# A change to a kernel

A Trainium2 kernel in raw Bass. Each change is traced through the code before it is run; then its result is given, and at the end why.

## The inputs

The reference program's inputs, by name, type and shape:

~~~text
x: float32 [2, 128, 64, 64]
L0_conv_qkv_w: float32 [2, 384, 128]
L0_conv_qkv_b: float32 [2, 384]
L0_conv_rpb: float32 [2, 4, 13, 13]
L0_conv_proj_w: float32 [2, 128, 128]
L0_conv_proj_b: float32 [2, 128]
L0_conv_ln_g: float32 [128]
L0_conv_ln_b: float32 [128]
L1_conv_w_qkv: float32 [384, 128]
L1_conv_w_kernel: float32 [36, 96]
L1_conv_b_kernel: float32 [36]
L1_conv_w_proj: float32 [128, 128]
L1_conv_alpha: float32 []
L1_conv_beta: float32 []
L2_attn_Wq: float32 [128, 128]
L2_attn_bq: float32 [128]
L2_attn_Wk: float32 [128, 128]
L2_attn_bk: float32 [128]
L2_attn_Wv: float32 [128, 128]
L2_attn_bv: float32 [128]
L2_ffn_sigma: float32 [16]
L2_ffn_phi: float32 [4096, 16]
L2_ffn_M_u: float32 [4, 3, 128, 128]
L2_ffn_M_phi_plus: float32 [4, 16, 128, 128]
L2_ffn_M_phi_minus: float32 [4, 16, 128, 128]
L2_ffn_log_weights: float32 [4]
L2_ffn_gumbel: float32 [4]
L3_attn_Wq: float32 [128, 128]
L3_attn_Wk: float32 [128, 128]
L3_attn_Wv: float32 [128, 128]
L3_ffn_router_w: float32 [128, 8]
L3_ffn_router_b: float32 [8]
L3_ffn_expert_w: float32 [8, 128, 128]
L3_ffn_expert_b: float32 [8, 128]
~~~

## The kernel

This version passes the check below. Parts that the changes do not touch are left out, as marked.

~~~python
from contextlib import ExitStack, contextmanager
import numpy as np
import concourse.bass as bass
from concourse import mybir
F32 = mybir.dt.float32
F32R = mybir.dt.float32r
ALU = mybir.AluOpType
ACT = mybir.ActivationFunctionType
AX = mybir.AxisListType
ds = bass.ds
B, C, H, W = 2, 128, 64, 64
L = H * W
N = B * L
CH = 512
NCH = L // CH
TPC = CH // 128
# ... lines 17 to 34 left out
BIG = 1.0e30
# ... lines 36 to 47 left out
    def block(self):
        with self.nc.Block() as block:
            yield block
        self.nc.all_engine_barrier(sems_to_clear=self.own)
def allocator(nc, ctx, tag):
    sb = lambda n, s, dtype=F32: ctx.enter_context(nc.sbuf_tensor(n + tag, s, dtype))
    pb = lambda n, s: ctx.enter_context(nc.psum_tensor(n + tag, s, F32))
    return sb, pb
def product(e, out, left, right, start, stop):
    (lh, ll), (rh, rl) = left, right
    e.matmul(out, lh, rl, start=start, stop=False)
    e.matmul(out, ll, rh, start=False, stop=False)
    return e.matmul(out, lh, rh, start=False, stop=stop)
def load_and_group_norm(nc, T, first):
    X, Y = T["X"], T["Y"]
    with ExitStack() as ctx:
        sb, pb = allocator(nc, ctx, "_0" if first else "_1")
# ... lines 65 to 70 left out
        ps = pb("gn_ps", [128, CH])
        S = Stage(nc, ctx, [("x_loaded", B * NCH // 2), "const_loaded", "stats_done", "aggr_done", "sq_done", "mom_done",
                            "grp_in_psum", "grp_done", "gvar_a", "gvar_b", "sd_done", "rstd_done"])
        with S.block() as block:
            @block.sync
            def _(e):
                if first:
                    for b in range(B):
                        for c in range(NCH // 2):
                            e.dma_start(X[:, b * L + c * 1024:b * L + (c + 1) * 1024],
                                        T["x"][b, :, c * 1024:(c + 1) * 1024]).then_inc(S["x_loaded"][b * NCH // 2 + c], 16)
                    for piece in S["x_loaded"]:
                        e.wait_ge(piece, 16)
# ... lines 84 to 93 left out
            def _(e):
                if first:
                    e.wait_ge(S["const_loaded"], 48)
                e.wait_ge(S["mom_done"], 1)
                e.matmul(ps[:, 0:2 * B], T["gmat"][:, :], mom[:, :, :].rearrange("p b m -> p (b m)"),
                         start=True, stop=True).then_inc(S["grp_in_psum"], 1)
# ... lines 100 to 135 left out
def neighbourhood_attention(nc, T):
    X, Y = T["X"], T["Y"]
    Yrows = Y[:, :].rearrange("p (r c) -> p r c", c=W)
    scale = -float(HD) ** -0.5
# ... lines 140 to 143 left out
    UNITS = SUB // 4
    PER = 2 * BANDS
    PASSES = [(layer, b) for layer in range(2) for b in range(B)]
    G = PER * len(PASSES)
    STEPS = 3 * NCH
    NQ, NS, NP, NV = 3, 3, 2, 4
    RUN = (WIN - 1) * RC + WIN
    PARTS = 4
    PROWS = H // PARTS
# ... lines 153 to 160 left out
        sb, pb = allocator(nc, ctx, "_na")
# ... lines 162 to 180 left out
        s_sb = [sb(f"na_s{i}", [128, UNITS, NK]) for i in range(NS)]
        nmax = sb("na_nmax", [128, NS, UNITS])
        p_sb = [sb(f"na_p{i}", [128, UNITS, NK]) for i in range(NP)]
        pt_sb = [sb(f"na_pt{i}", [128, UNITS, 128]) for i in range(2)]
# ... lines 185 to 188 left out
        o_sb = [sb(f"na_o{i}", [128, 256]) for i in range(2)]
        psS = [pb(f"na_psS{i}", [128, CH]) for i in range(2)]
        psT, psKV = pb("na_psT", [128, CH]), pb("na_psKV", [128, CH])
        psO = pb("na_psO", [128, 2, CH])
# ... lines 193 to 195 left out
        S = Stage(nc, ctx, [("x_loaded", B * NCH // 2), "const_loaded", "stats_done", "aggr_done", "sq_done", "mom_done",
                            "grp_in_psum", "grp_done", "gvar_a", "gvar_b", "sd_done", "rstd_done", ("normed", B),
                            "w_loaded", "mask_loaded", ("bias_loaded", 2), "pick_zero", "pick_done", "row_head_done", "fold_done",
                            "bq_done", "table_in_psum", "tables_done",
                            "k_in_psum", "v_in_psum", "q_in_psum", "k_out", "v_out", "q_out", ("v_stored", 2),
                            ("v_grouped", PARTS), ("v_loaded", NV), "q_masked", "s_in_psum", "s_biased", "s_max", "s_shifted", "p_done",
# ... lines 202 to 329 left out
                def project(j):
                    e.wait_ge(S["ot_copied"], 2 * (j + 1))
                    if j >= 1:
                        e.wait_ge(S["y_written"], j)
                    layer, at = PASSES[j // BANDS][0], j % 2 * 256
                    e.matmul(psP[:, at:at + 256], wp[layer], o_sb[j % 2][:, :], start=True, stop=True)\
                        .then_inc(S["proj_in_psum"], 1)
# ... lines 337 to 411 left out
                def exponentials(g):
                    e.wait_ge(S["s_shifted"], g + 1)
                    if g >= NP:
                        e.wait_ge(S["pt_in_psum"], g - NP + 1)
                    e.activation(p_sb[g % NP][:, :, :], s_sb[g % NS][:, :, :], ACT.Exp, scale=-1.0).then_inc(S["p_done"], 1)
                def copy_turned(g):
                    e.wait_ge(S["pt_in_psum"], g + 1)
                    if g >= 2:
                        e.wait_ge(S["o_in_psum"], g - 1)
                    e.activation(pt_sb[g % 2][0:NK, :, :].rearrange("p u q -> p (u q)"), psT[0:NK, :], ACT.Copy)\
                        .then_inc(S["pt_copied"], 1)
# ... lines 423 to 628 left out
def layer_norm_channels(nc, T, src, dst, tag, affine=None):
    X, NT = T["X"], L // 128
# ... lines 631 to 634 left out
        sb, pb = allocator(nc, ctx, "_" + tag)
# ... lines 636 to 638 left out
        rows = [sb(f"ln_rows{b}", [128, 128], F32R) for b in range(B)]
# ... lines 640 to 643 left out
        S = Stage(nc, ctx, ["c_in_psum", "squared", "centred", "v_summed", "sd_done", "rstd_done", "rows_high",
                            "rows_done", "r_in_psum", "scaled", "z_done"])
# ... lines 646 to 721 left out
        sb, _ = allocator(nc, ctx, "_l0")
        gain, bias = sb("ln_g", [128, 1]), sb("ln_b", [128, 1])
        S = Stage(nc, ctx, ["ln_loaded"])
        with S.block() as block:
            @block.sync
            def _(e):
                e.dma_start(gain[:, :], T["ln_g"].unsqueeze(1)).then_inc(S["ln_loaded"], 16)
                e.dma_start(bias[:, :], T["ln_b"].unsqueeze(1)).then_inc(S["ln_loaded"], 16)
                e.wait_ge(S["ln_loaded"], 32)
        layer_norm_channels(nc, T, T["Y"], None, "l0", affine=(gain, bias))
def conv_attention(nc, T):
    X, Y = T["X"], T["Y"]
    KH = K2 * HEADS
# ... lines 735 to 738 left out
    with ExitStack() as ctx:
        sb, pb = allocator(nc, ctx, "_c3")
# ... lines 741 to 793 left out
                def _(e):
                    e.wait_ge(P["w_turned"], 1)
                    e.activation(w_turned[:, :, :], ps_w[:, :, :], ACT.Copy).then_inc(P["w_turned_copied"], 1)
                    for c in range(NC2):
                        e.wait_ge(P["k_in_psum3"], c + 1)
                        e.activation(shifted(Kp, c, 4), grid(ps[0][c % 3]), ACT.Copy).then_inc(P["k_out3"], 1)
# ... lines 800 to 817 left out
                    e.tensor_scalar(alpha_ident[:, :], T["ident"][:, :], alpha[:, 0:1], None, ALU.mult)
# ... lines 819 to 824 left out
                        e.tensor_copy(compact[:, i * 3 * HEADS:(i + 1) * 3 * HEADS], T["ident"][:, 32 * i:32 * i + 3 * HEADS])
# ... lines 826 to 830 left out
        mx, sm, ri = (sb(n, [128, TPC, HEADS]) for n in ("c3_mx", "c3_sm", "c3_ri"))
# ... lines 832 to 840 left out
        scored = lambda c, k: c * 3 + k % 3 + 1
# ... lines 842 to 844 left out
        S = Stage(nc, ctx, ["q_in_psum3", "q_copied3", "prod_p", "prod_d", "scored", "l_copied", "lt_in_psum", "max_done",
                            "sub_done", "exp_done", "sum_done", "ri_done", "attn_done", "w_in_psum", "w_high", "w_split",
                            "spread", "m_done", "acc_done", "proj_in_psum3", "x_added"])
        steps = range(-2, NC2)
        inside = lambda c: 0 <= c < NC2
        NQ = len(parts)
# ... lines 851 to 867 left out
                def turn(c):
                    e.wait_ge(S["l_copied"], c + 1)
                    if c >= 1:
                        e.wait_ge(S["sub_done"], c)
                    for j in range(TPC):
                        mm = e.matmul(psLt[:, j * 128:j * 128 + KH], logits[:, j * 128:(j + 1) * 128], compact[:, :], start=True, stop=True)
                    mm.then_inc(S["lt_in_psum"], 1)
# ... lines 875 to 892 left out
                def project(c, h):
                    e.wait_ge(S["acc_done"], summed(c, parts[h][-1]))
                    if c >= 1 and h == 0:
                        e.wait_ge(S["x_added"], c)
                    e.matmul(psP[:, :], wproj[:, :], acc[h][:, :], start=(h == 0), stop=(h == NQ - 1)).then_inc(S["proj_in_psum3"], 1)
# ... lines 898 to 936 left out
                def exponentials(c):
                    e.wait_ge(S["sub_done"], c + 1)
                    e.activation(ex[:, :, :], ex[:, :, :], ACT.Exp).then_inc(S["exp_done"], 1)
# ... lines 940 to 991 left out
                def add(c):
                    e.wait_ge(S["proj_in_psum3"], NQ * (c + 1))
                    e.tensor_tensor(X[:, cols(c)], psP[:, :], X[:, cols(c)], ALU.add).then_inc(S["x_added"], 1)
# ... lines 995 to 1037 left out
def linear_attention(nc, T):
    X, Y = T["X"], T["Y"]
    with ExitStack() as ctx:
        sb, pb = allocator(nc, ctx, "_la")
        w, bias = sb("la_w", [128, 3, 128]), sb("la_b", [128, 3])
# ... lines 1043 to 1045 left out
        kvp, kv, bqkv = sb("la_kvp", [128, NCH]), sb("la_kv", [128, 1]), sb("la_bqkv", [128, 1])
# ... lines 1047 to 1052 left out
            def _(e):
                e.dma_start(w[:, :, :], T["la_w"]).then_inc(S0["la_loaded"], 16)
                e.dma_start(bias[:, :], T["la_b"]).then_inc(S0["la_loaded"], 16)
                e.wait_ge(S0["la_loaded"], 32)
        S = Stage(nc, ctx, ["k_in_psum_l", "v_in_psum_l", "k_copied", "kv_done", "kv_summed", "bqkv_done",
                            "q_in_psum_l", "q_scaled", "q_added"])
# ... lines 1059 to 1101 left out
                def _(e):
                    for c in range(NCH):
                        e.wait_ge(S["q_scaled"], c + 1)
                        e.tensor_tensor(X[:, cols(c)], X[:, cols(c)], t_sb[c % 2][:, :], ALU.add).then_inc(S["q_added"], 1)
# ... lines 1106 to 1109 left out
        sb, _ = allocator(nc, ctx, "_mix")
# ... lines 1111 to 1117 left out
        S = Stage(nc, ctx, ["small_loaded", ("mat_loaded", 4), "mu_loaded", "chain", "sig_done", "acc_step",
                            "both_done", "high_done", "split_done"])
# ... lines 1120 to 1213 left out
def spectral_inputs(nc, T, G):
    PC = 2048
    with ExitStack() as ctx:
        sb, pb = allocator(nc, ctx, "_fwd")
# ... lines 1218 to 1222 left out
        ps = [pb(f"fw_ps{i}", [128, CH]) for i in range(4)]
        NP = B * 128 * R // PC
        S = Stage(nc, ctx, ["u_stored", ("u_loaded", 4), "fwd_loaded", "phi_loaded", "f_in_psum", "f_copied",
                            ("piece_stored", NP), "filt_stored"])
# ... lines 1227 to 1285 left out
def spectral_slots(nc, T, G):
    KC, KN = 4, NF // 4
    PER = 4 * KC
    NPV = 5
    HALF = R // 2
    with ExitStack() as ctx:
        sb, pb = allocator(nc, ctx, "_slot")
        u_raw = [sb(f"sl_u{i}", [128, B, 2 * R]) for i in range(2)]
        f_raw = [sb(f"sl_f{i}", [128, NF, 2, R]) for i in range(2)]
        u_in = [[sb(f"sl_u{p}{i}", [128, B, 128], F32R) for p in "hl"] for i in range(2)]
        f_in = [[sb(f"sl_f{p}{kc}", [128, CH], F32R) for p in "hl"] for kc in range(KC)]
        v = [[sb(f"sl_v{p}{kc}", [128, KN, CH], F32R) for p in "hl"] for kc in range(KC)]
        y_sb = [sb(f"sl_y{i}", [128, B * 128]) for i in range(2)]
        o_sb = [sb(f"sl_o{i}", [128, B * 128]) for i in range(2)]
# ... lines 1300 to 1302 left out
        S = Stage(nc, ctx, [("slot_loaded", 2), "u_turned", "u_high", "u_split", "f_high", "f_split", "v_in_psum_s", "v_high",
                            "v_split", "mixed_s", "y_out", "y_turned", "y_copied", ("y_stored", 2)])
# ... lines 1305 to 1308 left out
        bank = lambda n: psV[n % NPV][:, :].rearrange("p (k q c) -> p k q c", k=KN, q=2)
        with S.block() as block:
# ... lines 1311 to 1353 left out
            def _(e):
# ... lines 1355 to 1388 left out
                def turn_outputs(u):
                    e.wait_ge(S["y_out"], u + 1)
                    for b in range(B):
                        tr = e.transpose(psY[u % 2][:, 256 + b * 128:256 + (b + 1) * 128], y_sb[u % 2][:, b * 128:(b + 1) * 128],
# ... lines 1393 to 1409 left out
            def _(e):
                def high(u, kc):
                    if u >= 1:
                        e.wait_ge(S["mixed_s"], KC * (u - 1) + kc + 1)
                    for q in range(4):
                        n = PER * u + 4 * kc + q
                        e.wait_ge(S["v_in_psum_s"], n + 1)
                        e.activation(v_out(0, kc, q), bank(n), ACT.Copy).then_inc(S["v_high"], 1)
                def inputs(u):
# ... lines 1419 to 1421 left out
                    e.activation(u_in[u % 2][0][:, :, :], psU[:, :, :], ACT.Copy).then_inc(S["u_high"], 1)
# ... lines 1423 to 1442 left out
            def _(e):
                def low(u, kc):
                    for q in range(4):
                        n = PER * u + 4 * kc + q
                        e.wait_ge(S["v_high"], n + 1)
                        e.tensor_tensor(v_out(1, kc, q), bank(n), v_out(0, kc, q), ALU.subtract).then_inc(S["v_split"], 1)
                def inputs(u):
                    e.wait_ge(S["u_high"], u + 1)
                    high, rest = (t[:, :, :] for t in u_in[u % 2])
                    e.tensor_tensor(rest, psU[:, :, :], high, ALU.subtract).then_inc(S["u_split"], 1)
                def outputs(u):
# ... lines 1454 to 1456 left out
                    e.tensor_copy(o_sb[u % 2][:, :], psY[u % 2][:, 256:512]).then_inc(S["y_copied"], 1)
# ... lines 1458 to 1470 left out
def spectral_inverse(nc, T):
    PC, NP = 2048, 8
    with ExitStack() as ctx:
        sb, pb = allocator(nc, ctx, "_inv")
# ... lines 1475 to 1477 left out
        ps = [pb(f"iv_ps{i}", [128, CH]) for i in range(4)]
        S = Stage(nc, ctx, ["inv_loaded", ("yh_loaded", NP), "i_in_psum", "i_act", "i_dve", ("o_stored", NP)])
        with S.block() as block:
# ... lines 1481 to 1493 left out
            def _(e):
                e.dma_start(inv[:, :], T["c_inv"]).then_inc(S["inv_loaded"], 16)
                for n in range(0, 4 * NP, 2):
# ... lines 1497 to 1500 left out
                    e.activation(out[p % 2][:, c * CH:(c + 1) * CH], ps[n % 4][0:NB, :], ACT.Copy).then_inc(S["i_act"], 1)
            @block.vector
            def _(e):
                for n in range(1, 4 * NP, 2):
                    e.wait_ge(S["i_in_psum"], n + 1)
                    p, c = divmod(n, 4)
                    if p >= 2 and c == 1:
                        e.wait_ge(S["o_stored"][p - 2], 16)
                    e.tensor_copy(out[p % 2][:, c * CH:(c + 1) * CH], ps[n % 4][0:NB, :]).then_inc(S["i_dve"], 1)
# ... lines 1510 to 1520 left out
def autoregressive(nc, T, G):
    X = T["X"]
    with ExitStack() as ctx:
        _, pb = allocator(nc, ctx, "_ar")
        ps = [pb(f"ar_ps{i}", [128, CH]) for i in range(2)]
        S = Stage(nc, ctx, ["ar_in_psum", "ar_added"])
        with nc.Fori(0, B) as b:
            with S.block() as block:
                @block.tensor
                def _(e):
                    for c in range(NCH):
                        if c >= 2:
                            e.wait_ge(S["ar_added"], c - 1)
                        for i in range(3):
                            mm = e.matmul(ps[c % 2][:, :], G["Mu"][:, i, :],
                                          G["U"][:, :, :].rearrange("p b c -> p (b c)")[:, ds(b * UL + UPAD + c * CH - i, CH)],
                                          start=(i == 0), stop=(i == 2))
                        mm.then_inc(S["ar_in_psum"], 1)
                @block.vector
                def _(e):
                    for c in range(NCH):
                        e.wait_ge(S["ar_in_psum"], c + 1)
                        x = X[:, ds(b * L + c * CH, CH)]
                        e.scalar_tensor_tensor(x, ps[c % 2][:, :], G["keep"][:, c:c + 1], x, ALU.mult, ALU.add)\
                            .then_inc(S["ar_added"], 1)
def spectral_output(nc, T, G):
    X = T["X"]
    with ExitStack() as ctx:
        sb, pb = allocator(nc, ctx, "_so")
        o_in = [sb(f"so_o{i}", [128, TPC, 128]) for i in range(NCH)]
        ps = [pb(f"so_ps{i}", [128, CH]) for i in range(2)]
        S = Stage(nc, ctx, [("seq_loaded", NCH), "so_in_psum", "so_added"])
        with nc.Fori(0, B) as b:
            with S.block() as block:
                @block.sync
                def _(e):
                    seq = T["y_seq"].rearrange("t (b c) -> t b c", b=B)
                    for c in range(NCH):
                        src = seq[c * CH:(c + 1) * CH, ds(b, 1), :].rearrange("(j p) b c -> p (j b) c", p=128)
                        e.dma_start(o_in[c][:, :, :], src).then_inc(S["seq_loaded"][c], 16)
                    for c in range(NCH):
                        e.wait_ge(S["seq_loaded"][c], 16)
                @block.tensor
                def _(e):
                    for c in range(NCH):
# ... lines 1566 to 1568 left out
                        for j in range(TPC):
                            tr = e.transpose(ps[c % 2][:, j * 128:(j + 1) * 128], o_in[c][:, j, :], T["ident"][:, :])
                        tr.then_inc(S["so_in_psum"], 1)
                @block.vector
                def _(e):
                    for c in range(NCH):
                        e.wait_ge(S["so_in_psum"], c + 1)
                        x = X[:, ds(b * L + c * CH, CH)]
                        e.scalar_tensor_tensor(x, ps[c % 2][:, :], G["keep"][:, c:c + 1], x, ALU.mult, ALU.add)\
                            .then_inc(S["so_added"], 1)
def spectral_bank(nc, T):
    with ExitStack() as ctx:
        sb, _ = allocator(nc, ctx, "_sp")
        G = {"keep": sb("sp_keep", [128, NCH])}
        for part in "hl":
            G["M" + part] = [sb(f"sp_M{part}{n}", [128, NF, 128], F32R) for n in range(2)]
        with ExitStack() as inner:
            sbi, _ = allocator(nc, inner, "_sp")
            G["U"], G["Mu"] = sbi("sp_U", [128, B, UL]), sbi("sp_Mu", [128, 3, 128])
            flat = G["U"][:, :, :].rearrange("p b c -> p (b c)")
            mixing_weights(nc, T, G)
            u_at = lambda c: flat[:, c // NCH * UL + UPAD + c % NCH * CH:c // NCH * UL + UPAD + (c % NCH + 1) * CH]
            layer_norm_channels(nc, T, T["X"], u_at, "sp")
            spectral_inputs(nc, T, G)
            autoregressive(nc, T, G)
        spectral_slots(nc, T, G)
        spectral_inverse(nc, T)
        spectral_output(nc, T, G)
# ... lines 1597 to 1790 stand in the diff
    NC2 = B * NCH
    NE = NC2 * MOE
    NG, NZ = 3, 4
    with ExitStack() as ctx:
        sb, pb = allocator(nc, ctx, "_ex")
        rw, rb, rank = sb("ex_rw", [128, MOE]), sb("ex_rb", [128, MOE]), sb("ex_rank", [128, MOE])
        ew, eb_in = sb("ex_ew", [128, MOE, 128]), sb("ex_ebin", [128, 128])
        eb = [sb(f"ex_eb{p}", [128, 128], F32R) for p in "hl"]
        pick = sb("ex_pick", [128, MOE], F32R)
        lg, t1, oh1, oh2, val = (sb("ex_" + n, [128, NT, MOE]) for n in ("lg", "t1", "oh1", "oh2", "val"))
        high = sb("ex_gh", [128, NT, MOE], F32R)
        gates = [sb(f"ex_g{b}", [128, NT, 128]) for b in range(B)]
        m1, m2 = sb("ex_m1", [128, NT]), sb("ex_m2", [128, NT])
        gate_t = [sb(f"ex_gt{i}", [128, CH], F32R) for i in range(2)]
        zg = [sb(f"ex_zg{i}", [128, CH]) for i in range(NZ)]
        out = [sb(f"ex_out{i}", [128, CH]) for i in range(2)]
        psL, psT = pb("ex_psL", [128, CH]), pb("ex_psT", [128, CH])
        psG = [pb(f"ex_psG{i}", [128, CH]) for i in range(NG)]
        psO = [pb(f"ex_psO{i}", [128, CH]) for i in range(2)]
        S0 = Stage(nc, ctx, ["ex_loaded", "eb_high"])
        with S0.block() as block:
            @block.sync
            def _(e):
# ... lines 1814 to 1817 left out
                for n, (dst, src) in enumerate(loads):
                    if n == len(loads) - 1:
                        e.wait_ge(S0["ex_loaded"], 16 * n)
                    e.dma_start(dst, src).then_inc(S0["ex_loaded"], 16)
                e.wait_ge(S0["ex_loaded"], 16 * len(loads))
            @block.vector
            def _(e):
                e.tensor_tensor(pick[:, :], T["ident"][:, 0:MOE], T["ident"][:, MOE:2 * MOE], ALU.add)
# ... lines 1826 to 1830 left out
                e.tensor_tensor(eb[1][:, :], eb_in[:, :], eb[0][:, :], ALU.subtract)
        S = Stage(nc, ctx, ["l_in_psum_e", "l_taken", "gate_chain", "lg_shifted", "exp_done_e", "g_ready", "gt_in_psum",
                            "gt_copied", "g_spread", "z_gated", "e_summed", "out_done", ("out_stored", NC2)])
        img = lambda c: Y[:, c * CH:(c + 1) * CH]
        with S.block() as block:
            @block.tensor
            def _(e):
                def logits(b, t0, n):
                    if b >= 1:
                        e.wait_ge(S["l_taken"], b)
                    for t in range(t0, t0 + n):
                        mm = e.matmul(psL[:, t * MOE:(t + 1) * MOE], Y[:, b * L + t * 128:b * L + (t + 1) * 128], rw[:, :],
                                      start=True, stop=True)
                    mm.then_inc(S["l_in_psum_e"], 1)
                def turn_gates(c):
# ... lines 1846 to 1849 left out
                    for j in range(TPC):
                        mm = e.transpose(psT[:, j * 128:(j + 1) * 128], gates[b][:, u * TPC + j, :], T["ident"][:, :])
                    mm.then_inc(S["gt_in_psum"], 1)
# ... lines 1853 to 1887 left out
            def _(e):
                def exponentials(b):
                    e.wait_ge(S["lg_shifted"], b + 1)
                    e.activation(lg[:, :, :], lg[:, :, :], ACT.Exp).then_inc(S["exp_done_e"], 1)
                exponentials(0)
                for c in range(NC2):
# ... lines 1894 to 1896 left out
                    e.activation(gate_t[c % 2][:, :], psT[:, :], ACT.Copy).then_inc(S["gt_copied"], 1)
# ... lines 1898 to 1900 left out
            def _(e):
# ... lines 1902 to 1938 left out
                def finish(c):
                    e.wait_ge(S["e_summed"], (c + 1) * MOE)
                    if c >= 2:
                        e.wait_ge(S["out_stored"][c - 2], 16)
                    e.tensor_tensor(out[c % 2][:, :], psO[c % 2][:, :], X[:, c * CH:(c + 1) * CH], ALU.add)\
                        .then_inc(S["out_done"], 1)
# ... lines 1945 to 1948 left out
                for n in range(NE):
# ... lines 1950 to 1953 left out
                    e.tensor_tensor(zg[n % NZ][:, :], psG[n % NG][:, :], img(c), ALU.mult).then_inc(S["z_gated"], 1)
# ... lines 1955 to 1966 left out
            def _(e):
                for c in range(NC2):
                    b, u = divmod(c, NCH)
                    e.wait_ge(S["out_done"], c + 1)
                    e.dma_start(T["out"][b, :, u * CH:(u + 1) * CH], out[c % 2][:, :]).then_inc(S["out_stored"][c], 16)
                for c in range(NC2):
                    e.wait_ge(S["out_stored"][c], 16)
def build_program(nc, T):
# ... lines 1975 to 1982 left out
    with ExitStack() as ctx:
        sb = lambda n, s: ctx.enter_context(nc.sbuf_tensor(n, s, F32))
        X = T["X"] = sb("X", [128, N])
        T["ident"], T["gmat"], T["eps"] = sb("ident", [128, 128]), sb("gmat", [128, 128]), sb("eps", [128, 1])
# ... lines 1987 to 1989 left out
        with nc.sbuf_tensor("Y", [128, N], F32) as Y:
# ... lines 1991 to 1998 left out
        with nc.sbuf_tensor("Y2", [128, N], F32) as Y:
# ... lines 2000 to 2007 left out
    at = np.zeros((9, 128, NKEY), np.int64)
# ... lines 2009 to 2019 left out
        ri, rin = axis(QR, RR, row_rel[rk], rk, H)
# ... lines 2021 to 2030 left out
    at, mask = _window_tables()
# ... lines 2032 to 2076 left out
    c, at = _constants()
# ... lines 2078 to 2104 left out
    rows = np.zeros((128, NF, 2 * R), np.float32)
    for blk in range(NB):
        rows[blk] = phi[:, blk * R + 1:blk * R + 1 + 2 * R]
# ... lines 2108 to 2125 left out
    T = {n[3:]: nc.dram_tensor(n, v.shape, _mybir.dt.from_np(v.dtype), kind="ExternalInput").ap()
         for n, v in arrays.items()}
# ... lines 2128 to 2131 left out
~~~

## The check

Each version is built for the chip and then run in the instruction-level simulator with its race detector on. The run must end, and the outputs must be finite and agree with the reference within bounds. A version can fail by a data race, a semaphore race, a deadlock, NaN or inf, wrong values, a read of memory that it has not written, or a refusal by the build. The simulator fills memory that was never written with NaN and refuses most reads of bytes that still belong to an earlier tile. The race detector takes semaphore waits and drains, with what follows from them, as order. Queue order serves between TensorE's matmuls and transposes, except in the row-tile case below; on another engine it does not order a compute instruction's write after an earlier compute instruction's read, whatever the distance. It also counts as data races, when nothing orders them, two engines on one PSUM bank and 32-partition quadrant, reads included; two matmuls from different row tiles of one tiling mode into one bank and quadrant; and two Pool instructions in which different Q7 cores both read or both write the same 16 partitions, the cores being counted from each operand's start partition. A wait on an engine's compute instruction covers its earlier compute instructions. Most reads of SBUF or PSUM bytes last written under another tensor's name are refused, padding included.

## Change 1, to the kernel above

~~~diff
--- before.py
+++ after.py
@@ -1597,194 +1597,273 @@
 def causal_attention(nc, T):
     X, Y = T["X"], T["Y"]
     NT = L // 128
+    PW2 = 256
+    PAIRS = NT // 2
     scale = float(C) ** -0.5
     with ExitStack() as ctx:
         sb, pb = allocator(nc, ctx, "_ca")
         w, causal = sb("ca_w", [128, 3, 128]), sb("ca_mask", [128, CH])
-        q_all, k_all = ([sb(f"ca_{n}{p}", [128, L], F32R) for p in "hl"] for n in "qk")
-        v_all = sb("ca_v", [128, NT, 128])
-        with ExitStack() as inner:
-            sbi, pbi = allocator(nc, inner, "_cai")
-            S = Stage(nc, inner, ["ca_loaded"])
-            with S.block() as block:
-                @block.sync
-                def _(e):
-                    e.dma_start(w[:, :, :], T["ca_w"]).then_inc(S["ca_loaded"], 16)
-                    e.dma_start(causal[:, :], T["c_causal"]).then_inc(S["ca_loaded"], 16)
-                    e.wait_ge(S["ca_loaded"], 32)
-        s_sb = [sb(f"ca_s{i}", [128, L]) for i in range(2)]
-        pt_sb = [sb(f"ca_pt{i}", [128, TPC, 128]) for i in range(3)]
-        z_in = [s_sb[i][:, 0:CH] for i in range(2)]
-        mx, nm, rs, ri = sb("ca_mx", [128, NT, NCH]), sb("ca_nm", [128, NT]), sb("ca_rs", [128, NT]), sb("ca_ri", [128, NT])
-        o_sb = [sb(f"ca_o{i}", [128, 128]) for i in range(2)]
-        ps = [pb(f"ca_ps{i}", [128, CH]) for i in range(8)]
-        psS, psT, psO, psX = ps[0:3], ps[3:5], ps[5:7], ps[7]
-        width = lambda i, c: min(CH, (i + 1) * 128 - c * CH)
-        pieces = [(i, c) for i in range(NT) for c in range(i // TPC + 1)]
-        P = Stage(nc, ctx, ["z_staged", "q_in_psum_c", "k_in_psum_c", "v_in_psum_c", "q_high_c", "k_high_c",
-                            "q_out_c", "k_out_c", "v_out_c"])
-        S = Stage(nc, ctx, ["s_in_psum_c", "s_copied", "nmax_done", "p_done_c", "pt_in_psum_c", "pt_act", "pt_dve", "pv_piece",
-                            "pv_done", "ri_done_c", "o_scaled_c", "ox_in_psum", "x_added_c"])
-        with nc.Fori(0, B) as b:
-            with P.block() as block:
-                @block.tensor
-                def _(e):
-                    for c in range(NCH):
-                        e.wait_ge(P["z_staged"], c + 1)
-                        if c >= 2:
-                            e.wait_ge(P["q_out_c"], c - 1)
-                            e.wait_ge(P["k_out_c"], c - 1)
-                            e.wait_ge(P["v_out_c"], c - 1)
-                        e.matmul(ps[c % 2][:, :], w[:, 0, :], z_in[c % 2], start=True, stop=True).then_inc(P["q_in_psum_c"], 1)
-                        e.matmul(ps[2 + c % 2][:, :], w[:, 1, :], z_in[c % 2], start=True, stop=True).then_inc(P["k_in_psum_c"], 1)
+        k_all, v_all = ([sb(f"ca_{n}{p}", [128, L], F32R) for p in "hl"] for n in "kv")
+        q_in = [sb(f"ca_q{p}", [128, PW2], F32R) for p in "hl"]
+        rows = [[sb(f"ca_s{t}", [128, (NT - 3 + t) * 128]) for t in range(2)], [sb("ca_s2", [128, (NT - 1) * 128])]]
+        pt = [[sb(f"ca_pt{p}{i}", [128, CH], F32R) for p in "hl"] for i in range(2)]
+        mx, nm = sb("ca_mx", [128, 2, 2, NCH]), sb("ca_nm", [128, 2, 2])
+        rs, total, ri = sb("ca_rs", [128, 2, 2, NCH]), sb("ca_sum", [128, 2, 2]), sb("ca_ri", [128, 2, 2])
+        r_sb = sb("ca_r", [128, PW2])
+        NS = 4
+        psS = [pb(f"ca_psS{i}", [128, CH]) for i in range(NS)]
+        psT = [pb(f"ca_psT{i}", [128, CH]) for i in range(2)]
+        psO = [pb(f"ca_psO{i}", [128, PW2]) for i in range(2)]
+        S = Stage(nc, ctx, ["ca_loaded", "s_in_psum_c", "s_taken", "high_done_c", "s_copied", "nmax_done", "exp_done_c", "t_in_psum_c",
+                            "p_high", "p_low", "pv_done", "sums_done", "ri_done_c", "r_copied", "x_added_c"])
+        ALL = B * PAIRS
+        steps = [(P, m) for P in range(ALL) for m in range(P % PAIRS + 1)]
+        first = {P: g for g, (P, m) in enumerate(steps) if m == 0}
+        end = lambda P: first[P] + P % PAIRS
+        ends_at = lambda g: steps[g][1] == steps[g][0] % PAIRS
+        def row(P, t, a, n):
+            b = P // PAIRS
+            if P % 2 and t:
+                return Y[:, b * L + a:b * L + a + n]
+            return rows[P % 2][t][:, a:a + n]
+        chunks = lambda P: P % PAIRS // 2 + 1
+        width = lambda P, t, x: min(CH, (2 * (P % PAIRS) + 1 + t) * 128 - x * CH)
+        def prepares(P, m):
+            return P + 1 < ALL and m == (PAIRS // 2 if P % PAIRS == PAIRS - 1 else 0)
+        def scored(P, m):
+            p = P % PAIRS
+            if P + 1 == ALL or m < 0:
+                return 0
+            n = 2 * chunks(P + 1)
+            if p == PAIRS - 1:
+                return n if m >= p - 3 else 0
+            if p < 2:
+                return n if m == p else 0
+            return min(n, -(-n * m // (p - 1)))
+        slot, piece, high = {}, {}, {}
+        def note_inputs(P):
+            if P % PAIRS % 2 == 0:
+                for key in (("k", P), ("v", P)):
+                    slot[key] = len(slot)
+                    high[key] = len(high)
+            slot["q", P] = len(slot)
+            high["q", P] = len(high)
+        def note_scores(P, a, n):
+            for i in range(a, n):
+                slot["s", P, i] = len(slot)
+        note_inputs(0)
+        note_scores(0, 0, 2)
+        for g in range(len(steps) + 2):
+            if g < len(steps):
+                P, m = steps[g]
+                if prepares(P, m):
+                    note_inputs(P + 1)
+                note_scores(P + 1, scored(P, m - 1), scored(P, m))
+            if g >= 2 and ends_at(g - 2):
+                slot["r", steps[g - 2][0]] = len(slot)
+        for P in range(ALL):
+            for i in range(2 * chunks(P)):
+                piece[P, i] = len(piece)
+        kv_pair = lambda P: P - P % 2
+        with S.block() as block:
+            @block.sync
+            def _(e):
+                e.dma_start(w[:, :, :], T["ca_w"]).then_inc(S["ca_loaded"], 16)
+                e.dma_start(causal[:, :], T["c_causal"]).then_inc(S["ca_loaded"], 16)
+            @block.tensor
+            def _(e):
+                def ring(key):
+                    n = slot[key]
+                    if n >= NS:
+                        e.wait_ge(S["s_taken"], n - NS + 1)
+                    return psS[n % NS]
+                def project(P):
+                    b, p = divmod(P, PAIRS)
+                    if p % 2 == 0:
+                        at = b * L + p // 2 * CH
+                        e.matmul(ring(("k", P))[:, :], w[:, 1, :], Y[:, at:at + CH], start=True, stop=True).then_inc(S["s_in_psum_c"], 1)
+                        bank = ring(("v", P))
                         for j in range(TPC):
-                            mm = e.matmul(ps[4 + c % 2][:, j * 128:(j + 1) * 128], z_in[c % 2][:, j * 128:(j + 1) * 128],
-                                          w[:, 2, :], start=True, stop=True)
-                        mm.then_inc(P["v_in_psum_c"], 1)
-                @block.scalar
-                def _(e):
-                    for c in range(NCH):
-                        e.wait_ge(P["q_in_psum_c"], c + 1)
-                        e.activation(q_all[0][:, c * CH:(c + 1) * CH], ps[c % 2][:, :], ACT.Copy, scale=scale)\
-                            .then_inc(P["q_high_c"], 1)
-                        e.wait_ge(P["k_in_psum_c"], c + 1)
-                        e.activation(k_all[0][:, c * CH:(c + 1) * CH], ps[2 + c % 2][:, :], ACT.Copy).then_inc(P["k_high_c"], 1)
-                        e.wait_ge(P["v_in_psum_c"], c + 1)
-                        e.activation(v_all[:, c * TPC:(c + 1) * TPC, :].rearrange("p j d -> p (j d)"), ps[4 + c % 2][:, :],
-                                     ACT.Copy).then_inc(P["v_out_c"], 1)
-                @block.vector
-                def _(e):
-                    def stage(c):
-                        if c >= 2:
-                            e.wait_ge(P["v_in_psum_c"], c - 1)
-                        e.tensor_copy(z_in[c % 2], Y[:, ds(b * L + c * CH, CH)]).then_inc(P["z_staged"], 1)
-                    stage(0)
-                    for c in range(NCH):
-                        if c + 1 < NCH:
-                            stage(c + 1)
-                        q_high, q_low, k_high, k_low = (t[:, c * CH:(c + 1) * CH] for t in (*q_all, *k_all))
-                        e.wait_ge(P["q_high_c"], c + 1)
-                        e.scalar_tensor_tensor(q_low, ps[c % 2][:, :], scale, q_high, ALU.mult, ALU.subtract)\
-                            .then_inc(P["q_out_c"], 1)
-                        e.wait_ge(P["k_high_c"], c + 1)
-                        e.tensor_tensor(k_low, ps[2 + c % 2][:, :], k_high, ALU.subtract).then_inc(P["k_out_c"], 1)
-            with S.block() as block:
-                first = {}
-                for n, (i, c) in enumerate(pieces):
-                    first.setdefault(i, n)
-                last = {i: n for n, (i, c) in enumerate(pieces)}
-                on_act = lambda n: n % 2 == 0
-                copied_by = lambda n: (n // 2 + 1)
-                @block.tensor
-                def _(e):
-                    def scores(i):
-                        for c in range(i // TPC + 1):
-                            n = first[i] + c
-                            if n >= 3:
-                                e.wait_ge(S["s_copied"], n - 2)
-                            product(e, psS[n % 3][:, 0:width(i, c)], [q[:, i * 128:(i + 1) * 128] for q in q_all],
-                                    [k[:, c * CH:c * CH + width(i, c)] for k in k_all], True, True).then_inc(S["s_in_psum_c"], 1)
-                    def turn(n):
-                        i, c = pieces[n]
-                        if c == 0:
-                            e.wait_ge(S["p_done_c"], i + 1)
-                        if n >= 2:
-                            e.wait_ge(S["pt_act"] if on_act(n - 2) else S["pt_dve"], copied_by(n - 2))
-                        for j in range(width(i, c) // 128):
-                            at = c * CH + j * 128
-                            tr = e.transpose(psT[n % 2][:, j * 128:(j + 1) * 128], s_sb[i % 2][:, at:at + 128], T["ident"][:, :])
-                        tr.then_inc(S["pt_in_psum_c"], 1)
-                    def values(n):
-                        i, c = pieces[n]
-                        e.wait_ge(S["pt_act"] if on_act(n) else S["pt_dve"], copied_by(n))
-                        if c == 0 and i >= 2:
-                            e.wait_ge(S["o_scaled_c"], i - 1)
-                        for j in range(width(i, c) // 128):
-                            k = c * TPC + j
-                            mm = e.matmul(psO[i % 2][:, 0:128], pt_sb[n % 3][:, j, :], v_all[:, k, :],
-                                          start=(k == 0), stop=(k == i))
-                        mm.then_inc(S["pv_piece"], 1)
-                    def output(i):
-                        e.wait_ge(S["o_scaled_c"], i + 1)
-                        if i >= 1:
-                            e.wait_ge(S["x_added_c"], i)
-                        e.transpose(psX[:, 0:128], o_sb[i % 2][:, :], T["ident"][:, :]).then_inc(S["ox_in_psum"], 1)
-                    scores(0)
-                    for i in range(NT):
-                        if i + 1 < NT:
-                            scores(i + 1)
-                        for n in range(first[i], last[i] + 1):
-                            turn(n)
-                            if n > first[i]:
-                                values(n - 1)
-                        values(last[i])
-                        if i >= 1:
-                            output(i - 1)
-                    output(NT - 1)
-                @block.vector
-                def _(e):
-                    def copy_scores(i):
-                        for c in range(i // TPC + 1):
-                            n = first[i] + c
-                            e.wait_ge(S["s_in_psum_c"], n + 1)
-                            if c == 0 and i >= 2:
-                                e.wait_ge(S["pt_in_psum_c"], last[i - 2] + 1)
-                            k = width(i, c)
-                            dst, m = s_sb[i % 2][:, c * CH:c * CH + k], mx[:, i, c:c + 1]
-                            if c == i // TPC:
-                                e.tensor_tensor_reduce(out=dst, in0=psS[n % 3][:, 0:k], in1=causal[:, CH - k:], scale=1.0,
-                                                       scalar=-2 * BIG, op0=ALU.add, op1=ALU.max, accum_out=m).then_inc(S["s_copied"], 1)
-                            else:
-                                e.tensor_scalar(dst, psS[n % 3][:, 0:k], 1.0, None, ALU.mult, ALU.max, accum_out=m)\
-                                    .then_inc(S["s_copied"], 1)
-                        e.wait_ge(S["s_copied"], last[i] + 1)
-                        e.tensor_reduce(nm[:, i:i + 1], mx[:, i, 0:i // TPC + 1], AX.X, ALU.max, negate=True).then_inc(S["nmax_done"], 1)
-                    def normalise(i):
-                        e.wait_ge(S["p_done_c"], i + 1)
-                        e.reciprocal(ri[:, i:i + 1], rs[:, i:i + 1]).then_inc(S["ri_done_c"], 1)
-                        e.wait_ge(S["ri_done_c"], i + 1)
-                        e.wait_ge(S["pv_piece"], last[i] + 1)
-                        if i >= 2:
-                            e.wait_ge(S["ox_in_psum"], i - 1)
-                        e.tensor_scalar(o_sb[i % 2][:, :], psO[i % 2][:, 0:128], ri[:, i:i + 1], None, ALU.mult).then_inc(S["o_scaled_c"], 1)
-                    def add(i):
-                        e.wait_ge(S["ox_in_psum"], i + 1)
-                        x = X[:, ds(b * L + i * 128, 128)]
-                        e.tensor_tensor(x, psX[:, 0:128], x, ALU.add).then_inc(S["x_added_c"], 1)
-                    copy_scores(0)
-                    for i in range(NT):
-                        if i + 1 < NT:
-                            copy_scores(i + 1)
-                        for n in range(first[i], last[i] + 1):
-                            if not on_act(n):
-                                e.wait_ge(S["pt_in_psum_c"], n + 1)
-                                if n >= 3:
-                                    e.wait_ge(S["pv_piece"], n - 2)
-                                k = width(*pieces[n]) // 128
-                                e.tensor_copy(pt_sb[n % 3][:, 0:k, :].rearrange("p j q -> p (j q)"), psT[n % 2][:, 0:k * 128])\
-                                    .then_inc(S["pt_dve"], 1)
-                        if i >= 1:
-                            add(i - 1)
-                        normalise(i)
-                    add(NT - 1)
-                @block.scalar
-                def _(e):
-                    def exponentials(i):
-                        e.wait_ge(S["nmax_done"], i + 1)
-                        row = s_sb[i % 2][:, 0:(i + 1) * 128]
-                        e.activation(row, row, ACT.Exp, bias=nm[:, i:i + 1], accum_out=rs[:, i:i + 1]).then_inc(S["p_done_c"], 1)
-                    exponentials(0)
-                    for i in range(NT):
-                        for n in range(first[i], last[i] + 1):
-                            if on_act(n):
-                                e.wait_ge(S["pt_in_psum_c"], n + 1)
-                                if n >= 3:
-                                    e.wait_ge(S["pv_piece"], n - 2)
-                                k = width(*pieces[n]) // 128
-                                e.activation(pt_sb[n % 3][:, 0:k, :].rearrange("p j q -> p (j q)"), psT[n % 2][:, 0:k * 128],
-                                             ACT.Copy).then_inc(S["pt_act"], 1)
-                        if i + 1 < NT:
-                            exponentials(i + 1)
+                            mm = e.matmul(bank[:, j * 128:(j + 1) * 128], Y[:, at + j * 128:at + (j + 1) * 128], w[:, 2, :],
+                                          start=True, stop=True)
+                        mm.then_inc(S["s_in_psum_c"], 1)
+                    at = b * L + p * PW2
+                    e.matmul(ring(("q", P))[:, 0:PW2], w[:, 0, :], Y[:, at:at + PW2], start=True, stop=True).then_inc(S["s_in_psum_c"], 1)
+                def scores(P, a, n):
+                    if a < n:
+                        e.wait_ge(S["s_taken"], slot["k", kv_pair(P)] + 1)
+                        e.wait_ge(S["s_taken"], slot["q", P] + 1)
+                    for i in range(a, n):
+                        t, x = divmod(i, chunks(P))
+                        k = width(P, t, x)
+                        product(e, ring(("s", P, i))[:, 0:k], [q[:, t * 128:(t + 1) * 128] for q in q_in],
+                                [kk[:, x * CH:x * CH + k] for kk in k_all], True, True).then_inc(S["s_in_psum_c"], 1)
+                def turn(g):
+                    P, m = steps[g]
+                    p = P % PAIRS
+                    e.wait_ge(S["exp_done_c"], piece[P, 2 * (m // 2) + 1] + 1)
+                    if g >= 2:
+                        e.wait_ge(S["p_low"], g - 1)
+                    for j in range(2):
+                        for t in range(2):
+                            if m == p and j == 1 and t == 0:
+                                continue
+                            at = 256 if m == p and j == 1 else j * 256 + t * 128
+                            tr = e.transpose(psT[g % 2][:, at:at + 128], row(P, t, (2 * m + j) * 128, 128), T["ident"][:, :])
+                    tr.then_inc(S["t_in_psum_c"], 1)
+                def values(g):
+                    P, m = steps[g]
+                    p = P % PAIRS
+                    out = psO[P % 2]
+                    e.wait_ge(S["p_low"], g + 1)
+                    e.wait_ge(S["s_taken"], slot["v", kv_pair(P)] + 1)
+                    if m == 0 and P >= 2:
+                        e.wait_ge(S["s_taken"], slot["r", P - 2] + 1)
+                    stationary = lambda k: [vv[:, k * 128:(k + 1) * 128] for vv in v_all]
+                    moving = lambda a, n: [pp[:, a:a + n] for pp in pt[g % 2]]
+                    if p == 0:
+                        product(e, out[:, 0:128], stationary(0), moving(0, 128), True, True)
+                        product(e, out[:, 128:256], stationary(0), moving(128, 128), True, False)
+                        mm = product(e, out[:, 128:256], stationary(1), moving(256, 128), False, True)
+                    elif m == p:
+                        product(e, out[:, 128:256], stationary(2 * m + 1), moving(256, 128), False, False)
+                        mm = product(e, out[:, :], stationary(2 * m), moving(0, 256), False, True)
+                    else:
+                        for j in range(2):
+                            mm = product(e, out[:, :], stationary(2 * m + j), moving(j * 256, 256), m == 0 and j == 0, False)
+                    mm.then_inc(S["pv_done"], 1)
+                    if m == p:
+                        e.wait_ge(S["ri_done_c"], P + 1)
+                        bank = ring(("r", P))
+                        for t in range(2):
+                            mm = e.matmul(bank[:, t * 128:(t + 1) * 128], ri[:, P % 2, t:t + 1].to_broadcast([128, 128]),
+                                          T["ident"][:, :], start=True, stop=True)
+                        mm.then_inc(S["s_in_psum_c"], 1)
+                e.wait_ge(S["ca_loaded"], 32)
+                project(0)
+                scores(0, 0, 2)
+                for g, (P, m) in enumerate(steps):
+                    turn(g)
+                    if prepares(P, m):
+                        project(P + 1)
+                    scores(P + 1, scored(P, m - 1), scored(P, m))
+                    if g >= 2:
+                        values(g - 2)
+                values(len(steps) - 2)
+                values(len(steps) - 1)
+            @block.scalar
+            def _(e):
+                def take(key):
+                    e.wait_ge(S["s_in_psum_c"], slot[key] + 1)
+                    return psS[slot[key] % NS]
+                def project(P):
+                    b, p = divmod(P, PAIRS)
+                    if p % 2 == 0:
+                        at = p // 2 * CH
+                        e.activation(k_all[0][:, at:at + CH], take(("k", P))[:, :], ACT.Copy).then_inc(S["high_done_c"], 1)
+                        e.activation(v_all[0][:, at:at + CH], take(("v", P))[:, :], ACT.Copy).then_inc(S["high_done_c"], 1)
+                    e.activation(q_in[0][:, :], take(("q", P))[:, 0:PW2], ACT.Copy, scale=scale).then_inc(S["high_done_c"], 1)
+                def exponentials(P, i):
+                    x, t = divmod(i, 2)
+                    e.wait_ge(S["nmax_done"], 2 * P + t + 1)
+                    if i < 2 and P >= 2:
+                        e.wait_ge(S["ri_done_c"], P - 1)
+                    part = row(P, t, x * CH, width(P, t, x))
+                    e.activation(part, part, ACT.Exp, bias=nm[:, P % 2, t:t + 1], accum_out=rs[:, P % 2, t, x:x + 1])\
+                        .then_inc(S["exp_done_c"], 1)
+                def copy_turned(g):
+                    P, m = steps[g]
+                    n = 384 if m == P % PAIRS else CH
+                    e.wait_ge(S["t_in_psum_c"], g + 1)
+                    if g >= 2:
+                        e.wait_ge(S["pv_done"], g - 1)
+                    e.activation(pt[g % 2][0][:, 0:n], psT[g % 2][:, 0:n], ACT.Copy).then_inc(S["p_high"], 1)
+                def copy_reciprocals(P):
+                    bank = take(("r", P))
+                    if P >= 1:
+                        e.wait_ge(S["x_added_c"], P)
+                    e.activation(r_sb[:, :], bank[:, 0:PW2], ACT.Copy).then_inc(S["r_copied"], 1)
+                project(0)
+                for i in range(2):
+                    exponentials(0, i)
+                for g in range(len(steps) + 2):
+                    if g < len(steps):
+                        P, m = steps[g]
+                        copy_turned(g)
+                        if prepares(P, m):
+                            project(P + 1)
+                        if m + 3 < 2 * chunks(P):
+                            exponentials(P, m + 3)
+                        if ends_at(g) and P + 1 < ALL:
+                            for i in range(min(3, 2 * chunks(P + 1))):
+                                exponentials(P + 1, i)
+                    if g >= 2 and ends_at(g - 2):
+                        copy_reciprocals(steps[g - 2][0])
+            @block.vector
+            def _(e):
+                def project(P):
+                    b, p = divmod(P, PAIRS)
+                    if p % 2 == 0:
+                        at = p // 2 * CH
+                        for name, dst in (("k", k_all), ("v", v_all)):
+                            e.wait_ge(S["high_done_c"], high[name, P] + 1)
+                            e.tensor_tensor(dst[1][:, at:at + CH], psS[slot[name, P] % NS][:, :], dst[0][:, at:at + CH], ALU.subtract)\
+                                .then_inc(S["s_taken"], 1)
+                    e.wait_ge(S["high_done_c"], high["q", P] + 1)
+                    e.scalar_tensor_tensor(q_in[1][:, :], psS[slot["q", P] % NS][:, 0:PW2], scale, q_in[0][:, :], ALU.mult, ALU.subtract)\
+                        .then_inc(S["s_taken"], 1)
+                def copy_scores(P, a, n):
+                    for i in range(a, n):
+                        t, x = divmod(i, chunks(P))
+                        e.wait_ge(S["s_in_psum_c"], slot["s", P, i] + 1)
+                        if i == 0 and P >= 2:
+                            e.wait_ge(S["t_in_psum_c"], end(P - 2) + 1)
+                        k = width(P, t, x)
+                        src, dst, m = psS[slot["s", P, i] % NS][:, 0:k], row(P, t, x * CH, k), mx[:, P % 2, t, x:x + 1]
+                        if x == chunks(P) - 1:
+                            e.tensor_tensor_reduce(out=dst, in0=src, in1=causal[:, CH - k:], scale=1.0, scalar=-2 * BIG,
+                                                   op0=ALU.add, op1=ALU.max, accum_out=m).then_inc(S["s_taken"], 1)
+                            e.wait_ge(S["s_taken"], slot["s", P, i] + 1)
+                            e.tensor_reduce(nm[:, P % 2, t:t + 1], mx[:, P % 2, t, 0:x + 1], AX.X, ALU.max, negate=True)\
+                                .then_inc(S["nmax_done"], 1)
+                        else:
+                            e.tensor_scalar(dst, src, 1.0, None, ALU.mult, ALU.max, accum_out=m).then_inc(S["s_taken"], 1)
+                def copy_turned(g):
+                    P, m = steps[g]
+                    n = 384 if m == P % PAIRS else CH
+                    e.wait_ge(S["p_high"], g + 1)
+                    if g >= 2:
+                        e.wait_ge(S["pv_done"], g - 1)
+                    e.tensor_tensor(pt[g % 2][1][:, 0:n], psT[g % 2][:, 0:n], pt[g % 2][0][:, 0:n], ALU.subtract).then_inc(S["p_low"], 1)
+                def reciprocals(P):
+                    e.wait_ge(S["exp_done_c"], piece[P, 2 * chunks(P) - 1] + 1)
+                    e.tensor_reduce(total[:, P % 2, :], rs[:, P % 2, :, 0:chunks(P)], AX.X, ALU.add).then_inc(S["sums_done"], 1)
+                    e.wait_ge(S["sums_done"], P + 1)
+                    if P >= 2:
+                        e.wait_ge(S["s_in_psum_c"], slot["r", P - 2] + 1)
+                    e.reciprocal(ri[:, P % 2, :], total[:, P % 2, :]).then_inc(S["ri_done_c"], 1)
+                def finish(P):
+                    b, p = divmod(P, PAIRS)
+                    x = X[:, b * L + p * PW2:b * L + (p + 1) * PW2]
+                    e.wait_ge(S["r_copied"], P + 1)
+                    e.wait_ge(S["pv_done"], end(P) + 1)
+                    e.tensor_tensor(r_sb[:, :], psO[P % 2][:, :], r_sb[:, :], ALU.mult).then_inc(S["s_taken"], 1)
+                    e.wait_ge(S["s_taken"], slot["r", P] + 1)
+                    e.tensor_tensor(x, r_sb[:, :], x, ALU.add).then_inc(S["x_added_c"], 1)
+                e.wait_ge(S["ca_loaded"], 32)
+                project(0)
+                copy_scores(0, 0, 2)
+                for g in range(len(steps) + 2):
+                    if g < len(steps):
+                        P, m = steps[g]
+                        copy_turned(g)
+                        if prepares(P, m):
+                            project(P + 1)
+                        copy_scores(P + 1, scored(P, m - 1), scored(P, m))
+                        if ends_at(g):
+                            reciprocals(P)
+                    if g >= 2 and ends_at(g - 2):
+                        finish(steps[g - 2][0])
 def experts(nc, T):
     X, Y = T["X"], T["Y"]
     NT = L // 128
~~~

### Trace

1. The diff replaces only `causal_attention`; in its order:
 - The `Fori` over b and the stages P and S are replaced by one block with one stage, unrolled over `ALL = B * PAIRS` = 32 pairs of query tiles.
 - SBUF: k_all, v_all [128, 4096] high/low, q_in 2x[128,256], rows (29, 30 and 31 tiles of 128), pt 4x[128,512], small mx/nm/rs/total/ri, r_sb. The odd pair's t=1 row lives in Y.
 - PSUM: psS four banks, psT two, psO two tensors of [128,256].
 - Python tables: steps, slot, piece, high; functions prepares, scored, note_inputs, note_scores.
 - Tensor: ring, project, scores, turn, values. Scalar: project, exponentials, copy_turned, copy_reciprocals. Vector: project, copy_scores, copy_turned, reciprocals, finish.

2. Space. Old large tensors per partition: q/k 64 KiB, v 16, s 32, pt 6, o 1, in all 119 KiB. New: k/v 64, q 2, rows 90 tiles x 512 B = 45, pt 8, r_sb 1, in all 120 KiB. Growth is about 1 KiB. Row lengths: even pair p=14 needs 29 and 30 tiles, odd p=15 t=0 needs 31; these are exactly the declared sizes.

3. Is the slot order the same on every engine? Table: inputs 0 take k=0, v=1, q=2, then s 3 and 4. Per g: inputs of P+1, scores of P+1, then r of the pair ended at g-2. Tensor: turn, project, scores, values (with r last). Vector: copy_turned, project, copy_scores, reciprocals, finish. Each `s_taken` increment is on Vector, in that order, so the counts match slot+1.

4. Does the row in Y destroy projection input? Odd P, pair p, writes columns 0 to (p+1)*256 of its batch. k/v for these columns came from `at = b * L + p // 2 * CH`, covering up to (p+1)*256 when p is odd, and q from p*256. `copy_scores` waits on `s_in_psum_c` of a score, a Tensor instruction after those projections, and a wait covers the earlier ones. Later projections read from (p+1)*256 on. Reuse by P+2 waits `t_in_psum_c` for `end(P - 2) + 1`. That holds.

5. k_all and v_all across the batch: project(16) is at P=15, m=8. Scores of P=15 were all issued during P=14. Values of P=15 issued by then reach m=5, while columns 0 to 511 are read by m=0 and 1. The ACT write waits for slot ("v",16), issued after them. No overlap.

6. Exponentials against turns: turn at m needs pieces up to 2*(m//2)+1. ACT issues up to three at the pair's start and piece m+3, if there is one, after step m. For m=2 piece 3 is needed; it was issued after m=0. For p=15 the last piece is 15, issued at m=12, ahead of turn 14. Pieces suffice. Both nmax values of P+1 are needed at the pair's end; `scored` reaches n at m=p-1 for p between 2 and 14, at m=p for p<2.

7. Accumulation flags: for p=0, three products, with `True` on each 128-column half; the second start clears bits after the first half is complete. For p>0 only m=0, j=0 starts over all 256 columns. Sums are right if each psO tensor has its own bank. Two 1 KiB tensors might share a bank; the Trainium skill does not say how raw allocation places them, so this stays open.

8. Blocking within one g. At iteration g the Tensor queue runs turn(g), project, scores, and only then `values(g - 2)`. ACT `copy_turned(g)` waits `e.wait_ge(S["pv_done"], g - 1)`, so it needs values(0) through values(g-2), i.e. the values call at the end of the same Tensor iteration. Vector `copy_turned(g)` waits `p_high` g+1 before Vector project and copy_scores of that iteration. So for g>=2 nothing Tensor waits for before values(g-2) may depend on a slot taken in Vector iteration g.

9. First trips. g=0 (P=0, m=0): project(1) uses slot 5 (q), scores 6 and 7. `scores` waits for q1 taken, s_taken >= 6. The Vector copy_turned(0) has no pv_done dependence since g<2, so it proceeds. g=1 (P=1, m=0): slots 8, 9, 10, no scores. g=2 (P=1, m=1): scores of P=2 in slots 11 to 14, the last needing s_taken >= 11, which Vector reaches in g=1. values(0) increments pv_done, after which r takes slot 15 and needs s_taken >= 12; Vector g=2 is free by then. No block.

10. Middle trip, P=5 (p=5): m=0 projects k, v, q of P=6, three slots, with `scored` = min(8, 0) = 0. m=1 scores ceil(8*1/4)=2. q was taken in the preceding iteration. At most four slots stand before values for such p, and the previous iteration's slots are all taken, so the ring of four suffices. P=15: project at m=8, scores at m=12; separated.

11. Batch change. Steps of P=0..15 number 136, so g=136 is P=16, m=0, p=0. `prepares(16, 0)`: P % PAIRS is 0, not 15, so it asks m == 0: true, project(17) runs here. `scored(16, 0)`: p<2 and m==p, n = 2*chunks(17) = 2; `scored(16, -1)` = 0. So `scores(17, 0, 2)` is also in g=136, the same layout as g=0, but now g>=2.

12. Tensor at g=136: turn(136) needs p_low >= 135, available. project(17) issues q. Then `e.wait_ge(S["s_taken"], slot["q", P] + 1)` waits for Vector to take q17. values(134) stands after this wait; pv_done is 134 (values 0 to 133).

13. Vector at g=136: `copy_turned(136)` waits p_high >= 137 and stands before project(17). ACT at g=136: `copy_turned(136)` waits pv_done >= 135, and its own project(17) stands after it. The only increment from 134 to 135 is values(134). Could another instruction take s_taken past q17's slot? Only Vector increments it, in order, and finish for pair 15 is later still (end(15)=135, finish at g=137). The cycle Tensor -> Vector -> ACT -> Tensor closes.

14. Weighing: the psO bank question is a possible race dependent on allocation. The cycle at g=136 depends on no timing and follows from printed counts. Pair 0 escapes it only through the `g >= 2` guard. The forecast is a deadlock, with all three engines standing at the first pair of the second batch.

Verdict before the run: it deadlocks (chance of passing: 4 in 100).

### Result

The version deadlocked.

~~~text
DeadlockException: Deadlock detected!
simulate(): machine quiescent with 7 timeline(s) still parked — deadlock:
  Core 0: ACT waits for PE, PE waits for DVE, DVE waits for ACT.
  The program has branches, so an instruction said to be still to come may never run.
  Core 0: ACT is stuck at I-40480 (Activation, kernel.py:1780): pv_done (Sem200) is 134 and must be >= 135. PE I-36834 (Matmult, kernel.py:60) would add 1, but comes 13 instructions after I-36819, where PE is stuck; 137 more instructions would add to it.
  Core 0: PE is stuck at I-36819 (EventSemaphore, just before kernel.py:58): s_taken (Sem179) is 196 and must be >= 197. DVE I-42320 (TensorScalarPtr, kernel.py:1813) would add 1, but comes 2 instructions after I-42317, where DVE is stuck; 187 more instructions would add to it.
  Core 0: DVE is stuck at I-42317 (EventSemaphore, just before kernel.py:1837): p_high (Sem202) is 136 and must be >= 137. ACT I-40480 (Activation, kernel.py:1780) would add 1, but ACT is stuck at it; 135 more instructions would add to it.
  Core 0: SP is stuck at I-43317 (EventSemaphore, just after kernel.py:1672): barrier_Pool_Activation_PE_DVE_SP_release (Sem97) is 0 and must be >= 1. PL I-43320 (EventSemaphore, just before kernel.py:51) would add 4, but comes 1 instruction after I-43319, where PL is stuck; 7 more instructions would add to it.
  ... the rest is left out
~~~

## Trying a fix

Steps 11 to 13 found it: PE's `s_taken` 196 below 197 is the wait for q17, DVE's `p_high` 136 below 137 is `copy_turned(136)`, ACT's `pv_done` 134 below 135 lacks `values(134)`. That call takes no slot, so it can precede `scores`.

~~~diff
--- before.py
+++ after.py
@@ -1747,6 +1747,8 @@
                     if prepares(P, m):
                         project(P + 1)
+                    if g >= 2 and not ends_at(g - 2):
+                        values(g - 2)
                     scores(P + 1, scored(P, m - 1), scored(P, m))
-                    if g >= 2:
+                    if g >= 2 and ends_at(g - 2):
                         values(g - 2)
                 values(len(steps) - 2)
~~~

At g=136 `values(134)` now follows `project(17)` and frees ACT, then Vector, before `scores` waits for q17. Calls that end a pair take slot r and stay behind `scores`, so the ring order still matches the table. From g=137 on the layout repeats the first batch. The remaining risk is a fault the deadlock hid, chiefly the open question whether the two 1 KiB `psO` tensors share a bank. Chance of passing: 80 in 100.

The patched version passed the check.

The pass confirms the cure: `values(134)` now precedes the wait for q17, though the patched version was not run on a chip. The order changes at every g where step g-2 does not end a pair and `scores` issues products, while only g=136 needed it; at each such g `scores` now comes after the products of `values(g - 2)`. The forecast's "repeats the first batch" is not exact: g=137 also issues `values(135)` and slot r15, which g=1 lacks.

## Why change 1 failed

The deciding rule comes from the code and the message bears it out: each wait needs an increment that stands behind another wait. Before the change, `Fori` ran each batch in two blocks, those of `P` and `S`, each closed by a barrier, and guards such as `if n >= 3` started afresh with each batch. A chip would hang too: the Trainium skill, "Debugging Trainium Hangs", names an unsatisfiable set of semaphore waits as a cause.

The trace in hindsight. The forecast of the trace was right. Steps 11 to 13 decided it, prepared by step 8. Step 12 left the `s_taken` value unnumbered; it recounts to 16 (k, v) + 16 (q) + 144 (scores) + 15 (r) for the first batch and 3 + 2 for pair 16, which is 196. Step 7 left open whether the two `psO` tensors share a bank, a point resting on unseen allocation. The patched version keeps those tensors and their flags, and the check found no conflict or wrong sum there.

To carry over. When per-batch loops are unrolled into one pipelined sequence, rerun the first short steps of the second batch, because guards such as `if g >= 2` no longer skip their waits. On each queue, check that no wait ahead of the delayed stage needs another engine to have passed a wait for that stage's own increment.
